# A change to a kernel

A Trainium2 kernel in raw Bass. Each change is traced through the code before it is run; then its result is given, and at the end why.

## The inputs

From the reference program:

~~~python
kernel_name = 'mk_vit_tower_d1_tok_img1024_r4_e47d9e'
~~~

The reference program's inputs, by name, type and shape:

~~~text
x: float32 [64, 3, 96, 96]
L0_tok_cls_token: float32 [1, 1, 256]
L0_tok_cls_pos_embedding: float32 [1, 1, 256]
L0_tok_ln1_g: float32 [768]
L0_tok_ln1_b: float32 [768]
L0_tok_W: float32 [768, 256]
L0_tok_bias: float32 [256]
L0_tok_ln2_g: float32 [256]
L0_tok_ln2_b: float32 [256]
L0_attn_Wqkv: float32 [256, 768]
L0_attn_bqkv: float32 [768]
L0_attn_Wout: float32 [256, 256]
L0_attn_bout: float32 [256]
L0_ffn_W1: float32 [1024, 256]
L0_ffn_b1: float32 [1024]
L0_ffn_W2: float32 [256, 1024]
L0_ffn_b2: float32 [256]
~~~

## The kernel

This version passes the check below. Parts that the changes do not touch are left out, as marked.

~~~python
from contextlib import ExitStack
import numpy as np
import concourse.bass as bass
from concourse import mybir
ALU = mybir.AluOpType
ACT = mybir.ActivationFunctionType
AX = mybir.AxisListType
F32 = mybir.dt.float32
BF16 = mybir.dt.bfloat16
B, CH, IMG, PS = 64, 3, 96, 16
HP = IMG // PS
TOK = HP * HP + 1
D = 256
NH, HD = 16, 16
F = 1024
PD = CH * PS * PS
KP = PD // 128
NT = B * TOK // 128
RL = B * TOK - 128 * NT
COLS = B * TOK
NP = B // 2
PW = 2 * TOK
K3 = 3 * TOK
# ... lines 24 to 30 stand in the diff
NW = F * D
def head_order():
    return [4 * r + 2 * c + e for c in range(2) for r in range(4) for e in range(2)]
def shape_constants():
    token = np.minimum(128 * np.arange(NT + 1)[None, :] + np.arange(128)[:, None], B * TOK - 1)
    pos = (token % TOK).astype(np.float32)
    inv = (1.0 / np.float32(10000.0) ** (np.arange(0, HD, 2, dtype=np.float32) / np.float32(HD))).astype(np.float32)
    ang = pos[:, :, None] * np.concatenate([inv, inv])
    cos, sin = np.cos(ang), np.sin(ang)
    sin[:, :, :HD // 2] *= -1
# ... lines 41 to 55 left out
FTAB = 128 + NH + 2 + 2 + 2 + TOK + D
NTAB = FTAB + 2 * (NT + 1) * HD
def live(t, n):
    return not isinstance(t, int) or 0 <= t < n
def steps(eng, body, first, last, end, begin=0):
    for s in range(begin, first):
        body(s, s % 2)
    with eng.Fori(first, last - 1, 2) as s:
        body(s, 0)
        body(s + 1, 1)
    for s in range(last, end):
        body(s, s % 2)
def vit_block(nc, a, out):
    with ExitStack() as ctx:
        def sb(name, shape, dt=F32):
            return ctx.enter_context(nc.sbuf_tensor(name, shape, dt))
        def sem(name):
            return ctx.enter_context(nc.semaphore(name))
        tab = sb("tab", [128, NTAB])
        ident = tab[:, 0:128]
        vmask_o, pmask_o = 128, 128 + NH
# ... lines 77 to 80 left out
        byp = sb("byp", [128, 2 * KP + 2])
        b1n, g1, b_v = byp[:, 0:KP], byp[:, KP:2 * KP], byp[:, 2 * KP:2 * KP + 2]
        wide = sb("wide", [128, 2 * D + F])
        g2, fb1, fb2 = wide[:, 0:D], wide[:, D:D + F], wide[:, D + F:2 * D + F]
        w_qk = sb("w_qk", [128, 2, 2 * D])
        w_v = sb("w_v", [128, 2, D])
        w_o = sb("w_o", [128, 2, D])
        w1t = sb("w1t", [128, 2, F], BF16)
        w2t = sb("w2t", [128, 8, D], BF16)
        pos_rows = sb("pos_rows", [K3, 5 * D], BF16)
        PE_ROWS, C_ROWS, QK_ROWS, O_ROWS = (0, D), (D, 2 * D), (2 * D, 4 * D), (4 * D, 5 * D)
        hot = sb("hot", [K3, COLS], BF16)
        onesf = sb("onesf", [128, 128])
        ones_c = sb("ones_c", [128, 1])
        nhalf = sb("nhalf", [128, 1])
        less_magic = sb("less_magic", [128, 1])
        identb = sb("identb", [128, 128], BF16)
        wabs = sb("wabs", [128, 2])
        wsc = sb("wsc", [128, 2])
# ... lines 100 to 107 stand in the diff
                n = int(np.prod(shape)) // (2 if dt == BF16 else 1)
                part = region[:, at:at + n]
                at += n
                if dt == BF16:
                    part = part.bitcast(BF16)
                if len(shape) > 1:
                    names = "abc"[:len(shape)]
                    sizes = {k: int(z) for k, z in zip(names, shape)}
                    part = part.rearrange(f"p ({' '.join(names)}) -> p {' '.join(names)}", **sizes)
                made.append(part)
            assert at <= region.shape[1], (at, region.shape)
            return made
        early = qkT[:, :, :].rearrange("p m c -> p (m c)")
        w_raw, offs, brow, bhi, bres, bmid = carve(early, [
            ([KP, D], F32), ([7 * D], F32), ([2 * D], F32), ([5 * D], BF16), ([5 * D], F32), ([5 * D], BF16)])
        cls0, cls1, b2n, bfix, qko = (offs[0:K3, a * D:b * D] for a, b in ((0, 1), (1, 2), (2, 3), (3, 4), (4, 7)))
        pix = ximg[:, :, :].rearrange("p t n -> p (t n)")
        GPX = 6 * PD
        w1, w2 = carve(pix[:, 0:GPX], [([2, F], F32), ([8, D], F32)])
        hd0, hd1, fq0, fq1, n2T0, n2T1 = carve(pix[:, 0:GPX], [
# ... lines 128 to 137 stand in the diff
            "cset crow bmix b_hi b_res b_mid b_done wg_done hot_done "
# ... lines 139 to 146 stand in the diff
        ).split()
        S = {n: sem(n) for n in names}
        ld_x = [sem(f"ld_x{t}") for t in range(NT + 1)]
        def cols(canvas, t, n):
            return canvas[:, :, bass.ds(128 * t, n)]
        def spread_row(v, n, parts=128):
            return bass.AP(v.tensor, v.offset, [[0, parts], [1, n]])
        def two(name, shape, dt=F32):
            return [sb(f"{name}{u}", shape, dt) for u in range(2)]
        xn = two("xn", [128, PD])
        xT = two("xT", [128, KP, 128])
        st = two("st", [128, 4, 6])
        mv = two("mv", [128, 4, 2])
# ... lines 160 to 165 stand in the diff
        qr = two("qr", [128, 2 * D])
        def rows(t):
            return RL if isinstance(t, int) and t == NT else 128
        def war(eng, s, t, behind=2):
            if not isinstance(t, int) or t >= behind:
                eng.wait_ge(S[s], t - behind + 1)
        def apart(eng, s, n):
            eng.wait_ge(s, n)
            eng.sem_inc(S["apart"], 1)
        ps_xT = bass.AP(ps, 0, [[4096, 128], [128, KP], [1, 128]])
        def ps_y(u):
# ... lines 177 to 199 stand in the diff
        def _(sp):
            def load_x(t):
                n = rows(t)
                sp.dma_start(ximg[0:n, t, :], a["x"][128 * t:128 * t + n, :]).then_inc(ld_x[t], 16)
            w_rows = a["W"].rearrange("(k p) n -> p k n", p=128)
            load_x(0)
            sp.dma_start(w_raw[:, 0:3, :], w_rows[:, 0:3, :]).then_inc(S["ld_w"], 16)
            sp.dma_start(offs[0:48, :], spread_row(a["offsets"], 7 * D, 48)).then_inc(S["ld_offs"], 16)
# ... lines 208 to 220 stand in the diff
                n = rows(t)
                sp.dma_start(flat_out[128 * t:128 * t + n, :], ob[t % 2][0:n, :]).then_inc(S[f"stored{t % 2}"], 16)
            sp.wait_ge(S["stored0"], 16 * (NT // 2 + 1))
            sp.wait_ge(S["stored1"], 16 * (NT // 2))
        @block.tensor
        def _(pe):
            pe.wait_ge(S["ld_w"], 32)
            pe.wait_ge(S["ld_byp"], 16)
            for k in range(KP):
                mm = pe.matmul(ps[0:K3, 6, 0:D], bass.AP(byp, k, [[2 * KP + 2, 128], [0, K3]]), w_raw[:, k, :],
# ... lines 231 to 236 stand in the diff
            def turn_pixels(t):
                pe.wait_ge(S["x_norm"], t + 1)
                war(pe, "x_evac", t, 1)
                n = rows(t)
                for k in range(KP):
                    mm = pe.transpose(ps_xT[:, k, 0:n], xn[t % 2][0:n, 128 * k:128 * k + 128], ident[0:n, 0:n])
                mm.then_inc(S["x_turned"], 1)
            def patch_product(t):
                pe.wait_ge(S["x_evac"], t + 1)
                war(pe, "y_mid", t)
                if t == 0:
                    pe.wait_ge(S["wg_done"], 1)
                n, dst = rows(t), ps_y(t % 2)
                for k in range(KP):
                    pe.matmul(dst[0:n, :], xT[t % 2][:, k, 0:n], w_in[:, k, :], start=(k == 0), stop=False)
                if t == 0:
                    pe.wait_ge(S["hot_done"], 1)
                    pe.wait_ge(S["b_done"], 1)
                add_rows(dst[0:n, :], t, C_ROWS).then_inc(S["y_ready"], 1)
# ... lines 256 to 264 stand in the diff
                mm.then_inc(S["h_turned"], 1)
            def qk_product(t):
                pe.wait_ge(S["h_canvas"], t + 1)
                war(pe, "qk_rot", t, 1)
                if t == 0:
                    pe.wait_ge(S["ld_qk"], 16)
# ... lines 271 to 277 stand in the diff
                war(pe, "qk_canvas", t, 1)
                n = rows(t)
                for k in range(4):
                    mm = pe.transpose(ps_qkT[:, k, 0:n], qr[t % 2][0:n, 128 * k:128 * k + 128], ident[0:n, 0:n])
                mm.then_inc(S["qk_turned"], 1)
            def patch_step(s):
# ... lines 284 to 287 left out
                if live(s - 1, NT + 1):
                    patch_product(s - 1)
                if live(s, NT + 1):
# ... lines 291 to 298 stand in the diff
            pe.wait_ge(S["x_evac"], NT + 1)
# ... lines 300 to 387 stand in the diff
                pe.wait_ge(S["g_stage"], t + 1)
                war(pe, "r_sum", t, 1)
                n = rows(t)
                for k in range(2):
                    pe.matmul(ps_z[0:n, :], aS[u][:, k, 0:n], w_o[:, k, :], start=(k == 0), stop=False)
                add_rows(ps_z[0:n, :], t, O_ROWS).then_inc(S["z_ready"], 1)
            def turn_n(t, u):
                pe.wait_ge(S["r_q"], t + 1)
                war(pe, "n_evac", t, 1)
                n = rows(t)
                for k in range(2):
                    mm = pe.transpose(ps_nT[:, k, 0:n], nq[u][0:n, 128 * k:128 * k + 128], identb[0:n, 0:n])
                mm.then_inc(S["n_turned"], 1)
            def up(t, u):
# ... lines 402 to 404 left out
                for j in range(2):
                    for k in range(2):
                        mm = pe.matmul(ps_f(u)[0:n, 512 * j:512 * j + 512], nT[u][:, k, 0:n],
                                       w1t[:, k, 512 * j:512 * j + 512], start=(k == 0), stop=(k == 1))
                mm.then_inc(S["f_ready"], 1)
            def turn_hidden(t, u):
# ... lines 411 to 413 left out
                for k in range(8):
                    mm = pe.transpose(ps_n2T[:, k, 0:n], fq[u][0:n, 128 * k:128 * k + 128], identb[0:n, 0:n])
                mm.then_inc(S["f_turned"], 1)
            def down(t, u):
# ... lines 418 to 420 left out
                for k in range(8):
                    mm = pe.matmul(ps_e[0:n, :], n2T[u][:, k, 0:n], w2t[:, k, :], start=(k == 0), stop=(k == 7))
                mm.then_inc(S["e_ready"], 1)
            def ffn_step(s, u):
# ... lines 425 to 429 left out
                    out_product(s, u)
                if live(s - 2, NT + 1):
                    turn_n(s - 2, u)
# ... lines 433 to 440 stand in the diff
            v.memset(onesf[:, :], 1.0)
            v.memset(ones_c[:, :], 1.0)
            v.memset(less_magic[:, :], -MAGIC)
            v.memset(nhalf[:, :], -0.5).then_inc(S["cset"], 1)
            def htile(t):
                return h[:, :, :].rearrange("p t d -> p (t d)")[:, bass.ds(D * t, D)]
# ... lines 447 to 476 left out
            def y_centre(t):
                n = rows(t)
                v.scalar_tensor_tensor(out=ymid[t % 2][0:n, :], in0=ps_y(t % 2)[0:n, :], scalar=mv[t % 2][0:n, 1, 0:1],
                                       in1=g2[0:n, :], op0=ALU.subtract, op1=ALU.mult).then_inc(S["y_mid"], 1)
            def h_first(t):
# ... lines 482 to 485 left out
                v.scalar_tensor_tensor(out=h[0:n, t, :], in0=ymid[t % 2][0:n, :], scalar=rs[t % 2][0:n, 1:2],
                                       in1=ps_pos[0:n, :], op0=ALU.mult, op1=ALU.add).then_inc(S["h_ready"], 1)
# ... lines 488 to 511 left out
            v.wait_ge(S["ld_offs"], 32)
            v.tensor_tensor(cls0, cls0, cls1, ALU.add).then_inc(S["bmix"], 1)
            v.scalar_tensor_tensor(out=b2n, in0=b2n, scalar=tcol(patch_o), in1=tab[0:K3, pe_o:pe_o + D],
                                   op0=ALU.mult, op1=ALU.add).then_inc(S["bmix"], 1)
            v.wait_ge(S["crow"], 1)
            v.tensor_tensor(bfix, ps[0:K3, 6, 0:D], bfix, ALU.add).then_inc(S["bmix"], 1)
            v.wait_ge(S["bmix"], 2)
            v.scalar_tensor_tensor(out=brow[0:K3, 0:D], in0=cls0, scalar=tcol(cls_o), in1=b2n,
                                   op0=ALU.mult, op1=ALU.add).then_inc(S["bmix"], 1)
            v.wait_ge(S["bmix"], 3)
            v.tensor_scalar(brow[0:K3, D:2 * D], bfix, tcol(patch_o), None, ALU.mult).then_inc(S["bmix"], 1)
            v.wait_ge(S["b_hi"], 1)
# ... lines 524 to 529 stand in the diff
            def rotate_cos(t):
                u = t % 2
                v.wait_ge(S["qk_ready"], t + 1)
                war(v, "qk_sum", t)
                n = rows(t)
                cosb = bass.AP(tab, cos_o + HD * t, [[NTAB, n], [0, nh], [1, HD]])
                v.tensor_tensor(qa[u][0:n, :].rearrange("p (h d) -> p h d", d=HD),
                                ps_qk[0:n, :].rearrange("p (h d) -> p h d", d=HD), cosb, ALU.mult)
            def rotate_sin(t):
# ... lines 539 to 542 left out
                v.tensor_tensor(qb[u][0:n, :].rearrange("p (h a i) -> p h a i", a=2, i=HD // 2), turned, sinb,
                                ALU.mult).then_inc(S["qk_rot"], 1)
# ... lines 545 to 573 left out
            leave_out(pos_rows[:, qo], bmid[0:K3, qo], 1, bres[0:K3, qo]).then_inc(S["b_done"], 1)
# ... lines 575 to 577 left out
            v.tensor_scalar(wsc[:, :], ps_w, 1.0 / NW, EPS, ALU.mult, ALU.max).then_inc(S["w_sc"], 1)
            v.wait_ge(S["w_sc"], 1)
            v.reciprocal(wrc[:, :], wsc[:, :]).then_inc(S["w_rc"], 1)
            def ternary(i, wf, wt):
                v.wait_ge(S["w_rc"], 1)
                v.tensor_scalar(wf[:, :, :], wf[:, :, :], wrc[:, i:i + 1], MAGIC, ALU.mult, ALU.add
# ... lines 584 to 586 left out
                v.tensor_scalar(wf[:, :, :], wf[:, :, :], -MAGIC, -1.0, ALU.add, ALU.max).then_inc(S["w_q"], 1)
                yield
                v.wait_ge(S["w_q"], 2 * i + 2)
                v.tensor_scalar(wt[:, :, :], wf[:, :, :], 1.0, None, ALU.min).then_inc(S["w_done"], 1)
                yield
            for _ in ternary(0, w1, w1t):
# ... lines 593 to 645 stand in the diff
                v.tensor_tensor(htile(t)[0:n], ps_z[0:n, :], htile(t)[0:n], ALU.add).then_inc(S["r_sum"], 1)
                yield
                apart(v, S["r_sum"], t + 1)
# ... lines 649 to 654 left out
                v.tensor_scalar(rs[u][0:n, 3:4], mv[u][0:n, 3, 1:2], EPS, None, ALU.add).then_inc(S["r_var"], 1)
                yield
            def normalise_tokens(t, u):
                v.wait_ge(S["r_rstd"], t + 1)
                n = rows(t)
                v.tensor_scalar(hn[u][0:n, :], htile(t)[0:n], mv[u][0:n, 3, 0:1], rs[u][0:n, 3:4],
                                ALU.subtract, ALU.mult).then_inc(S["r_norm"], 1)
            def quantise(x, i, src, dst, t, u, before, free=None):
# ... lines 663 to 674 left out
                v.reciprocal(sc[u][0:n, c + 2:c + 3], sc[u][0:n, c + 1:c + 2]).then_inc(S[f"{x}_rc"], 1)
# ... lines 676 to 686 left out
                v.tensor_scalar(dst[0:n, :], src[0:n, :], -MAGIC, None, ALU.add).then_inc(S[f"{x}_q"], 1)
                yield
            def finish(t, u):
# ... lines 690 to 695 left out
                v.scalar_tensor_tensor(out=ob[u][0:n, :], in0=ps_e[0:n, :], scalar=sc[u][0:n, 7:8],
                                       in1=htile(t)[0:n], op0=ALU.mult, op1=ALU.add).then_inc(S["e_out"], 1)
# ... lines 698 to 711 left out
        def _(act):
            act.dma_start(byp[:], a["by_partition"]).then_inc(S["ld_byp"], 16)
            act.dma_start(tab[:, 0:FTAB], a["table"][:, 0:FTAB]).then_inc(S["ld_tab"], 16)
            act.dma_start(w_raw[:, 3:6, :], a["W"].rearrange("(k p) n -> p k n", p=128)[:, 3:6, :]).then_inc(S["ld_w"], 16)
            act.dma_start(offs[48:112, :], spread_row(a["offsets"], 7 * D, 64)).then_inc(S["ld_offs"], 16)
            act.dma_start(wide[:, :], spread_row(a["rows"], 2 * D + F)).then_inc(S["ld_wide"], 16)
            act.dma_start(tab[:, FTAB:NTAB], a["table"][:, FTAB:NTAB]).then_inc(S["ld_rot"], 16)
            act.preload_act_table(ACT.Exp)
            def pixels_normal(t):
# ... lines 721 to 724 left out
                act.activation(xn[t % 2][0:n, :], ximg[0:n, t, :], ACT.Identity, bias=nmr[t % 2][0:n, 0:1],
                               scale=rs[t % 2][0:n, 0:1]).then_inc(S["x_norm"], 1)
            def pixels_out(t):
                act.wait_ge(S["x_turned"], t + 1)
                war(act, "y_ready", t)
                n = rows(t)
                act.activation(xT[t % 2][:, :, 0:n], ps_xT[:, :, 0:n], ACT.Copy).then_inc(S["x_evac"], 1)
            def h_normal(t):
                act.wait_ge(S["h_nmr"], t + 1)
                war(act, "h_turned", t)
                n = rows(t)
                act.activation(hn[t % 2][0:n, :], h[0:n, t, :], ACT.Identity, bias=nmr[t % 2][0:n, 1:2],
# ... lines 737 to 754 stand in the diff
                    qk_out(s - 6)
                if live(s, NT + 1):
                    pixels_out(s)
# ... lines 758 to 760 left out
            for k in range(KP):
                ins = act.activation(w_in[:, k, :], w_raw[:, k, :], ACT.Copy, scale=g1[:, k:k + 1])
            ins.then_inc(S["wg_done"], 1)
            pixels_out(0)
            qo, py = slice(2 * D, 5 * D), slice(0, 2 * D)
            act.wait_ge(S["bmix"], 5)
# ... lines 767 to 773 stand in the diff
            for s in range(1, NT - 2):
                patch_step(s)
            act.wait_ge(S["ld_f1"], 16)
            act.activation(w1t[:, :, :], w1[:, :, :], ACT.Abs, accum_out=wabs[:, 0:1]).then_inc(S["w_abs"], 1)
            patch_step(NT - 2)
            act.wait_ge(S["ld_f2"], 16)
# ... lines 780 to 819 stand in the diff
                war(act, "f_ready", t)
                n = rows(t)
                act.activation(nT[u][:, :, 0:n], ps_nT[:, :, 0:n], ACT.Copy).then_inc(S["n_evac"], 1)
            def hidden_scaled(t, u):
                act.wait_ge(S["f_ready"], t + 1)
                act.wait_ge(S["r_dsc"], t + 1)
                war(act, "f_q", t)
                n = rows(t)
                act.activation(hd[u][0:n, :], ps_f(u)[0:n, :], ACT.Copy, scale=sc[u][0:n, 3:4]
# ... lines 829 to 839 left out
            def hidden_out(t, u):
# ... lines 841 to 843 left out
                act.activation(n2T[u][:, :, 0:n], ps_n2T[:, :, 0:n], ACT.Copy).then_inc(S["f_evac"], 1)
# ... lines 845 to 853 left out
                if live(s - 2, NT + 1):
                    n_out(s - 2, u)
            steps(act, ffn_step, F_FIRST, F_LAST, NT + 6)
# ... lines 857 to 862 stand in the diff
                pool.tensor_tensor(rs[u][0:n, i:i + 1], rs[u][0:n, i:i + 1], nhalf[0:n, :], ALU.pow
                                   ).then_inc(S[done], 1)
            def add_rotated(t):
                u = t % 2
                pool.wait_ge(S["qk_rot"], t + 1)
                war(pool, "qk_turned", t)
                n = rows(t)
                pool.tensor_tensor(qr[u][0:n, :], qa[u][0:n, :], qb[u][0:n, :], ALU.add).then_inc(S["qk_sum"], 1)
            def shift(i, c, t, ready, done):
                pool.wait_ge(S[ready], t + 1)
                n = rows(t)
                pool.tensor_scalar(nmr[t % 2][0:n, i:i + 1], mv[t % 2][0:n, c, 0:1], rs[t % 2][0:n, c:c + 1], -1.0,
                                   ALU.mult, ALU.mult).then_inc(S[done], 1)
# ... lines 876 to 888 left out
            pool.wait_ge(S["ld_tab"], 16)
            pool.tensor_scalar(hot[:, :].rearrange("p (b t) -> p b t", t=TOK),
                               bass.AP(tab, hot_o, [[NTAB, K3], [0, B], [1, TOK]]), 1.0, None, ALU.mult
# ... lines 892 to 919 stand in the diff
                n = rows(t)
                if isinstance(t, int) and t < F_FIRST:
                    pool.wait_ge(S["o_canvas"], min(NP, (128 * t + 127) // PW + 1) if t < 2 else NP)
                pool.tensor_tensor(aS[u][:, :, 0:n], qkT[:, 0:2, bass.ds(128 * t, n)],
                                   bass.AP(ones_c, 0, [[1, 128], [0, 2], [0, n]]), ALU.mult
                                   ).then_inc(S["g_stage"], 1)
            def add_down_offset(t, u):
# ... lines 927 to 929 left out
                pool.tensor_tensor(ht, ht, fb2[0:n, :], ALU.add).then_inc(S["r_bias"], 1)
            def add_up_offset(t, u):
                pool.wait_ge(S["f_scaled"], t + 1)
                n = rows(t)
                pool.tensor_tensor(hd[u][0:n, :], hd[u][0:n, :], fb1[0:n, :], ALU.add).then_inc(S["f_bias"], 1)
# ... lines 935 to 983 left out
~~~

## The check

Each version is built for the chip and then run in the instruction-level simulator with its race detector on. The run must end, and the outputs must be finite and agree with the reference within bounds. A version can fail by a data race, a semaphore race, a deadlock, NaN or inf, wrong values, a read of memory that it has not written, or a refusal by the build. The simulator fills memory that was never written with NaN and refuses most reads of bytes that still belong to an earlier tile. The race detector takes semaphore waits and drains, with what follows from them, as order. Queue order serves between TensorE's matmuls and transposes, except in the row-tile case below; on another engine it does not order a compute instruction's write after an earlier compute instruction's read, whatever the distance. It also counts as data races, when nothing orders them, two engines on one PSUM bank and 32-partition quadrant, reads included; two matmuls from different row tiles of one tiling mode into one bank and quadrant; and two Pool instructions in which different Q7 cores both read or both write the same 16 partitions, the cores being counted from each operand's start partition. A wait on an engine's compute instruction covers its earlier compute instructions. Most reads of SBUF or PSUM bytes last written under another tensor's name are refused, padding included.

## Change 1, to the kernel above

~~~diff
--- before.py
+++ after.py
@@ -24,7 +24,8 @@
 SPAN = 64 + TOK
 V3 = 3 * TOK
 VW = HD + 1
-HG = 6
+HC = NH // 2
+VROW = 2 * HC * VW
 EPS = 1e-5
 MAGIC = 12582912.0
 QB = 127.0
@@ -100,8 +101,8 @@
         wrc = sb("wrc", [128, 2])
         ximg = sb("ximg", [128, NT + 1, PD])
         h = sb("h", [128, NT + 1, D])
-        hnT = sb("hnT", [128, 2, COLS])
-        qkT = sb("qkT", [128, 4, COLS])
+        qkT = sb("qkT", [128, 6, COLS])
+        vsc = nc.dram_tensor("vsc", (COLS + 16, VROW), F32, kind="Internal").ap()
         def carve(region, layout):
             at, made = 0, []
             for shape, dt in layout:
@@ -128,10 +129,11 @@
             ([F], F32), ([F], F32), ([F], BF16), ([F], BF16), ([8, 128], BF16), ([8, 128], BF16)])
         hd, fq, n2T = (hd0, hd1), (fq0, fq1), (n2T0, n2T1)
         later = carve(pix[:, GPX:NT * PD], 2 * [
-            ([2, PW], F32), ([2, 2, PW], F32), ([NH], F32), ([NH * TOK], F32), ([HG, 128], F32), ([2, 2, V3], F32),
-            ([2, NH * VW], F32), ([NH], F32), ([D], F32),
-            ([2, 128], F32), ([D], BF16), ([2, 128], BF16), ([8], F32), ([D], F32)])
-        qst, kst, mx, pr, pT, vds, vbd, rec, at, aS, nq, nT, sc, ob = zip(later[:14], later[14:])
+            ([NH, 64], F32), ([HC, 2, TOK], F32), ([NH], F32), ([NH], F32),
+            ([2, 128], F32), ([D], BF16), ([2, 128], BF16), ([8], F32), ([D], F32)]
+            + 4 * [([2, 2, HC * VW], F32)] + 4 * [([D], F32)])
+        pr, pT, mx, rec, aS, nq, nT, sc, ob = zip(later[:9], later[9:18])
+        vb, at = later[18:22], later[22:26]
         ps = ctx.enter_context(nc.psum_tensor("ps", [128, 8, 512], F32))
         names = (
             "apart ld_tab ld_rot ld_w ld_byp ld_offs ld_wide ld_qk ld_v ld_o ld_f1 ld_f2 "
@@ -139,8 +141,9 @@
             "x_stat x_aggr x_var x_rstd x_nmr x_norm x_turned x_evac y_ready pos_ready y_stat y_aggr y_var y_rstd y_mid h_ready "
             "h_stat h_aggr h_var h_rstd h_nmr h_norm h_turned h_canvas qk_ready qk_rot qk_sum qk_turned qk_canvas "
             "w_abs w_tot w_sc w_rc w_q w_done "
-            "a_init a_stage s_ready s_max s_sub s_exp p_turned bank5 p5_evac p_evac v_evac v_turned v_block "
-            "o_ready o_rec o_norm o_canvas "
+            "orow v_ready v_evac v_ones v_stored0 v_stored1 v_zero vb0 vb1 vb2 vb3 "
+            "a_init s_ready s_max s_sub s_exp p_turned4 p_turned5 p_evac4 p_evac5 "
+            "o_ready o_rec o_norm o_turned4 o_turned5 o_canvas4 o_canvas "
             "g_stage z_ready r_sum r_stat r_aggr r_var r_rstd r_norm r_amax r_xs r_rc r_dsc r_rnd r_q r_bias n_turned "
             "n_evac f_ready f_scaled f_bias f_gelu f_amax f_xs f_rc f_dsc f_rnd f_q f_turned f_evac e_ready e_out "
             "stored0 stored1"
@@ -160,6 +163,8 @@
         rs = two("rs", [128, 4])
         nmr = two("nmr", [128, 2])
         ymid = two("ymid", [128, D])
+        hnT = two("hnT", [128, 2, 128])
+        vt = two("vt", [128, 2, HC, VW])
         hn = two("hn", [128, D])
         qa = two("qa", [128, 2 * D])
         qb = two("qb", [128, 2 * D])
@@ -177,23 +182,26 @@
             return ps[:, (2, 7)[u], 0:D]
         ps_pos = ps[:, 3, 0:D]
         ps_hT = ps[:, 4, 0:D].rearrange("p (k c) -> p k c", k=2)
+        ps_v = ps[:, 4, D:2 * D]
         ps_qk = ps[:, 5, :]
         ps_qkT = ps[:, 6, :].rearrange("p (k c) -> p k c", k=4)
-        ps_s = bass.AP(ps, 0, [[4096, 128], [512, 4], [TOK, 4], [1, TOK]])
-        ps_pT = ps[:, 4, 0:5 * SPAN].rearrange("p (g c) -> p g c", c=SPAN)
-        ps_p5 = ps[:, 5, 0:SPAN]
-        ps_aT = ps[:, 5, 128:128 + 2 * SPAN].rearrange("p (m c) -> p m c", m=2)
-        ps_v = ps[:, 5, 352:352 + 2 * PW].rearrange("p (m c) -> p m c", m=2)
-        ps_vT = ps[:, 6, :]
+        ps_s = bass.AP(ps, 0, [[4096, SPAN], [512, 4], [TOK, 4], [1, TOK]])
         ps_w = ps[:, 0, 0:2]
-        ps_o = ps[:, 7, 0:NH * VW].rearrange("p (h c) -> p h c", c=VW)
+        O_AT = 4 * SPAN
+        def ps_pT(b):
+            return bass.AP(ps, 512 * b, [[4096, SPAN], [SPAN, 4], [64, 2], [1, TOK]])
+        def ps_aT(b):
+            return bass.AP(ps, 512 * b + O_AT, [[4096, 128], [64, 2], [1, TOK]])
+        def ps_o(u):
+            return ps[0:SPAN, 6 + u, 0:NH * VW].rearrange("p (h c) -> p h c", c=VW)
+        def tiles_of(p):
+            return (PW * p + PW - 1) // 128 + 1
         ps_z = ps[:, 0, 0:D]
         ps_nT = ps[:, 1, 0:128].bitcast(BF16).rearrange("p (k c) -> p k c", k=2)
         def ps_f(u):
             return bass.AP(ps, 1024 + 1024 * u, [[4096, 128], [1, F]])
         ps_n2T = ps[:, 6, :].bitcast(BF16).rearrange("p (k c) -> p k c", k=8)
         ps_e = ps[:, 7, 0:D]
-        A_FIRST, A_LAST = 6, NP
         F_FIRST, F_LAST = 8, NT
         block = ctx.enter_context(nc.Block())
         @block.sync
@@ -208,13 +216,35 @@
             load_x(1)
             sp.dma_start(w_qk[:], a["Wqk"].rearrange("(k p) n -> p k n", p=128)).then_inc(S["ld_qk"], 16)
             load_x(2)
-            for t in range(3, NT + 1):
+            sp.dma_start(w_o[:], a["Wo"].rearrange("(k p) n -> p k n", p=128)).then_inc(S["ld_o"], 16)
+            load_x(3)
+            sp.dma_start(w_v[:], a["Wv"].rearrange("(k p) n -> p k n", p=128)).then_inc(S["ld_v"], 16)
+            for t in range(4, NT + 1):
                 load_x(t)
-            sp.dma_start(w_v[:], a["Wv"].rearrange("(k p) n -> p k n", p=128)).then_inc(S["ld_v"], 16)
-            sp.dma_start(w_o[:], a["Wo"].rearrange("(k p) n -> p k n", p=128)).then_inc(S["ld_o"], 16)
-            sp.wait_ge(S["x_norm"], 6)
-            sp.dma_start(w1[:], a["W1"].rearrange("(k p) n -> p k n", p=128)).then_inc(S["ld_f1"], 16)
-            sp.dma_start(w2[:], a["W2"].rearrange("(k p) n -> p k n", p=128)).then_inc(S["ld_f2"], 16)
+            def store_values(t):
+                n = 128 if t < NT else RL + 16
+                sp.wait_ge(S["v_evac"], t + 1)
+                sp.dma_start(vsc[128 * t:128 * t + n, :], vt[t % 2][0:n, :, :, :].rearrange("p e g c -> p (e g c)")
+                             ).then_inc(S[f"v_stored{t % 2}"], 16)
+            def load_values(p):
+                if p < 4:
+                    sp.wait_ge(S["v_zero"], 1)
+                else:
+                    sp.wait_ge(S["o_ready"], p - 3)
+                for e in range(2):
+                    src = bass.AP(vsc.tensor, PW * p * VROW + e * HC * VW,
+                                  [[VROW, 48], [TOK * VROW, 2], [1, HC * VW]])
+                    sp.dma_start(vb[p % 4][64 * e:64 * e + 48, :, e, :], src).then_inc(S[f"vb{p % 4}"], 16)
+            for t in range(NT + 1):
+                store_values(t)
+                if t == 3:
+                    sp.wait_ge(S["x_norm"], 6)
+                    sp.dma_start(w1[:], a["W1"].rearrange("(k p) n -> p k n", p=128)).then_inc(S["ld_f1"], 16)
+                    sp.dma_start(w2[:], a["W2"].rearrange("(k p) n -> p k n", p=128)).then_inc(S["ld_f2"], 16)
+            sp.wait_ge(S["v_stored0"], 16 * (NT // 2 + 1))
+            sp.wait_ge(S["v_stored1"], 16 * (NT // 2))
+            for p in range(NP):
+                load_values(p)
             flat_out = out.rearrange("b t d -> (b t) d")
             for t in range(NT + 1):
                 sp.wait_ge(S["e_out"], t + 1)
@@ -231,6 +261,12 @@
                                start=(k == 0), stop=(k == KP - 1))
             mm.then_inc(S["crow"], 1)
             pe.wait_ge(S["ld_tab"], 16)
+            def out_offset():
+                pe.wait_ge(S["ld_o"], 16)
+                for k in range(2):
+                    mm = pe.matmul(ps[0:K3, 5, 0:D], bass.AP(byp, 2 * KP + k, [[2 * KP + 2, 128], [0, K3]]),
+                                   w_o[:, k, :], start=(k == 0), stop=(k == 1))
+                mm.then_inc(S["orow"], 1)
             def add_rows(dst, t, which, only=False):
                 a0, a1 = which
                 return pe.matmul(dst, hot[:, bass.ds(128 * t, rows(t))], pos_rows[:, a0:a1], start=only, stop=True)
@@ -256,9 +292,19 @@
             def position_rows(t):
                 war(pe, "h_ready", t, 1)
                 add_rows(ps_pos[0:rows(t), :], t, PE_ROWS, only=True).then_inc(S["pos_ready"], 1)
+            def value_product(t):
+                pe.wait_ge(S["h_canvas"], t + 1)
+                war(pe, "v_evac", t, 1)
+                if t == 0:
+                    pe.wait_ge(S["ld_v"], 16)
+                n = rows(t)
+                for k in range(2):
+                    mm = pe.matmul(ps_v[0:n, :], hnT[t % 2][:, k, 0:n], w_v[:, k, :], start=(k == 0), stop=(k == 1))
+                mm.then_inc(S["v_ready"], 1)
             def turn_h(t):
                 pe.wait_ge(S["h_norm"], t + 1)
                 war(pe, "h_canvas", t, 1)
+                war(pe, "v_evac", t, 2)
                 n = rows(t)
                 for k in range(2):
                     mm = pe.transpose(ps_hT[:, k, 0:n], hn[t % 2][0:n, 128 * k:128 * k + 128], ident[0:n, 0:n])
@@ -271,7 +317,7 @@
                     pe.wait_ge(S["b_done"], 2)
                 n = rows(t)
                 for k in range(2):
-                    pe.matmul(ps_qk[0:n, :], hnT[:, k, 128 * t:128 * t + n], w_qk[:, k, :], start=(k == 0), stop=False)
+                    pe.matmul(ps_qk[0:n, :], hnT[t % 2][:, k, 0:n], w_qk[:, k, :], start=(k == 0), stop=False)
                 add_rows(ps_qk[0:n, :], t, QK_ROWS).then_inc(S["qk_ready"], 1)
             def turn_qk(t):
                 pe.wait_ge(S["qk_sum"], t + 1)
@@ -291,8 +337,11 @@
                     turn_pixels(s)
                 if live(s - 4, NT + 1):
                     qk_product(s - 4)
+                    value_product(s - 4)
                 if live(s - 3, NT + 1):
                     turn_h(s - 3)
+                if s == 1:
+                    out_offset()
             for s in range(NT + 2):
                 patch_step(s)
             pe.wait_ge(S["w_abs"], 2)
@@ -300,88 +349,68 @@
             pe.matmul(ps_w, onesf[:, :], wabs[:, :], start=True, stop=True).then_inc(S["w_tot"], 1)
             for s in range(NT + 2, NT + 5):
                 patch_step(s)
-            def scores(p, u):
-                pe.wait_ge(S["a_stage"], p + 1)
+            def scores(p):
+                pe.wait_ge(S["qk_canvas"], tiles_of(p))
                 war(pe, "s_sub", p, 1)
                 for c in range(2):
                     for r in range(4):
                         for i in range(2):
-                            lhs = qst[u][32 * r:32 * r + 32, c, TOK * i:TOK * i + TOK]
-                            rhs = kst[u][32 * r:32 * r + 32, :, c, TOK * i:TOK * i + TOK]
-                            o0 = 2 * TOK * c
-                            dst = ps[64 * i:64 * i + TOK, r, o0:o0 + 2 * TOK].rearrange("p (e t) -> p e t", e=2)
-                            mm = pe.matmul(dst, lhs, rhs, start=True, stop=True)
+                            at0 = PW * p + TOK * i
+                            rhs = bass.AP(qkT, qkT[32 * r:32 * r + 32, 2 + c, at0:at0 + TOK].offset,
+                                          [[6 * COLS, 32], [2 * COLS, 2], [1, TOK]])
+                            dst = ps[64 * i:64 * i + TOK, r, 2 * TOK * c:2 * TOK * c + 2 * TOK]
+                            mm = pe.matmul(dst.rearrange("p (e t) -> p e t", e=2),
+                                           qkT[32 * r:32 * r + 32, c, at0:at0 + TOK], rhs, start=True, stop=True)
                 mm.then_inc(S["s_ready"], 1)
-            def values(p, u):
-                for m in range(2):
-                    for k in range(2):
-                        mm = pe.matmul(ps_v[:, m, :], w_v[:, k, 128 * m:128 * m + 128],
-                                       hnT[:, k, bass.ds(PW * p, PW)], start=(k == 0), stop=(k == 1))
-                return mm
-            def turn_probs(p, u):
+            def turn_probs(p, b):
                 pe.wait_ge(S["s_exp"], p + 1)
-                war(pe, "p_evac", p, 1)
-                for g in range(HG - 1):
-                    mm = pe.transpose(ps_pT[0:V3, g, :], pr[u][0:SPAN, V3 * g:V3 * g + V3], ident[0:SPAN, 0:SPAN])
-                mm.then_inc(S["p_turned"], 1)
-            def turn_last_probs(p, u):
-                return pe.transpose(ps_p5[0:TOK, :], pr[u][0:SPAN, V3 * (HG - 1):NH * TOK], ident[0:SPAN, 0:SPAN])
-            def turn_values(p, u):
-                pe.wait_ge(S["v_evac"], p + 1)
-                war(pe, "v_block", p, 1)
-                for i in range(2):
-                    for m in range(2):
-                        mm = pe.transpose(ps_vT[0:V3, D * i + 128 * m:D * i + 128 * m + 128], vds[u][:, m, i, :],
-                                          ident)
-                mm.then_inc(S["v_turned"], 1)
-            def attend(p, u):
-                pe.wait_ge(S["p_evac"], p + 1)
-                pe.wait_ge(S["v_block"], p + 1)
-                pe.wait_ge(S["p5_evac"], p + 1)
-                war(pe, "o_norm", p, 1)
-                for g in range(HG):
-                    n = 3 * VW if g < HG - 1 else VW
-                    k = V3 if g < HG - 1 else TOK
+                war(pe, f"p_evac{b}", p, 1)
+                for g in range(4):
+                    at0 = 2 * 64 * (4 * (b - 4) + g)
+                    flat = pr[p % 2][0:SPAN, :, :].rearrange("p h t -> p (h t)")
+                    mm = pe.transpose(ps[0:SPAN, b, SPAN * g:SPAN * g + SPAN], flat[:, at0:at0 + SPAN],
+                                      ident[0:SPAN, 0:SPAN])
+                mm.then_inc(S[f"p_turned{b}"], 1)
+            def turn_out(p, b):
+                pe.wait_ge(S["o_norm"], p + 1)
+                pe.wait_ge(S[f"p_evac{b}"], min(p + 2, NP))
+                war(pe, "o_canvas4" if b == 4 else "o_canvas", p, 1)
+                m = b - 4
+                pe.transpose(ps[:, b, O_AT:O_AT + SPAN], at[p % 4][0:SPAN, 128 * m:128 * m + 128],
+                             ident[0:SPAN, 0:SPAN]).then_inc(S[f"o_turned{b}"], 1)
+            def attend(p):
+                pe.wait_ge(S["p_evac4"], p + 1)
+                pe.wait_ge(S["p_evac5"], p + 1)
+                pe.wait_ge(S[f"vb{p % 4}"], 32 * (p // 4 + 1))
+                war(pe, "o_norm", p)
+                for g in range(HC):
                     for i in range(2):
-                        mm = pe.matmul(ps[64 * i:64 * i + TOK, 7, 3 * VW * g:3 * VW * g + n],
-                                       pT[u][0:k, g, 64 * i:64 * i + TOK],
-                                       vbd[u][0:k, i, 3 * VW * g:3 * VW * g + n], start=True, stop=True)
+                        rhs = vb[p % 4][0:SPAN, i, :, VW * g:VW * g + VW]
+                        dst = ps[64 * i:64 * i + TOK, 6 + p % 2, 2 * VW * g:2 * VW * g + 2 * VW]
+                        mm = pe.matmul(dst.rearrange("p (e c) -> p e c", e=2), pT[p % 2][0:SPAN, g, i, :], rhs,
+                                       start=True, stop=True)
                 mm.then_inc(S["o_ready"], 1)
-            def turn_out(p, u):
-                pe.wait_ge(S["o_norm"], p + 1)
-                for m in range(2):
-                    mm = pe.transpose(ps_aT[:, m, 0:SPAN], at[u][0:SPAN, 128 * m:128 * m + 128],
-                                      ident[0:SPAN, 0:SPAN])
-                return mm
-            def attention_step(s, u):
-                if live(s, NP) and not (isinstance(s, int) and s == 0):
-                    scores(s, u)
+            def attention_step(s):
+                if live(s, NP) and s > 0:
+                    scores(s)
+                if live(s - 3, NP):
+                    turn_out(s - 3, 5)
+                    turn_out(s - 3, 4)
+                if live(s - 2, NP):
+                    attend(s - 2)
                 if live(s - 1, NP):
-                    pe.wait_ge(S["v_evac"], s)
-                    pe.wait_ge(S["s_exp"], s)
-                if live(s - 2, NP):
-                    pe.wait_ge(S["p5_evac"], s - 1)
-                if live(s - 4, NP):
-                    pe.wait_ge(S["o_canvas"], s - 3)
-                if live(s, NP):
-                    mm = values(s, u)
-                if live(s - 1, NP):
-                    mm = turn_last_probs(s - 1, 1 - u)
-                if live(s - 3, NP):
-                    mm = turn_out(s - 3, 1 - u)
-                mm.then_inc(S["bank5"], 1)
-                if live(s - 1, NP):
-                    turn_probs(s - 1, 1 - u)
-                    turn_values(s - 1, 1 - u)
-                if live(s - 2, NP):
-                    attend(s - 2, u)
-            pe.wait_ge(S["a_init"], 2)
-            scores(0, 0)
+                    turn_probs(s - 1, 4)
+                    turn_probs(s - 1, 5)
+            pe.wait_ge(S["a_init"], 1)
+            scores(0)
             patch_step(NT + 5)
             patch_step(NT + 6)
-            pe.wait_ge(S["ld_v"], 16)
             pe.wait_ge(S["qk_canvas"], NT + 1)
-            steps(pe, attention_step, A_FIRST, A_LAST, NP + 1)
+            pe.wait_ge(S["v_evac"], NT + 1)
+            pe.wait_ge(S["qk_rot"], NT + 1)
+            pe.wait_ge(S["a_init"], 2)
+            for s in range(NP + 1):
+                attention_step(s)
             pe.wait_ge(S["ld_o"], 16)
             pe.wait_ge(S["w_done"], 2)
             def out_product(t, u):
@@ -433,8 +462,8 @@
                 if live(s - 5, NT + 1):
                     down(s - 5, 1 - u)
             ffn_step(0, 0)
-            attention_step(NP + 1, (NP + 1) % 2)
-            attention_step(NP + 2, (NP + 2) % 2)
+            attention_step(NP + 1)
+            attention_step(NP + 2)
             steps(pe, ffn_step, F_FIRST, F_LAST, NT + 6, begin=1)
         @block.vector
         def _(v):
@@ -524,6 +553,8 @@
             leave_out(bres[0:K3, py], bhi[0:K3, py], 0, brow[0:K3, :]).then_inc(S["b_res"], 1)
             v.wait_ge(S["b_mid"], 1)
             leave_out(pos_rows[:, py], bmid[0:K3, py], 1, bres[0:K3, py]).then_inc(S["b_done"], 1)
+            v.wait_ge(S["orow"], 1)
+            v.tensor_tensor(qko[:, 2 * D:3 * D], ps[0:K3, 5, 0:D], qko[:, 2 * D:3 * D], ALU.add).then_inc(S["bmix"], 1)
             v.wait_ge(S["b_hi"], 2)
             leave_out(bres[0:K3, qo], bhi[0:K3, qo], 0, qko).then_inc(S["b_res"], 1)
             nh = 2 * NH
@@ -593,53 +624,43 @@
                 pass
             patch_step(NT + 3)
             patch_step(NT + 4)
-            v.memset(ps[:, 0:4, :], 1.0)
-            v.memset(ps[:, 7, :], 1.0)
-            for u in range(2):
-                v.tensor_copy(vbd[u][:, :, :].rearrange("p i (h c) -> p i h c", c=VW)[:, :, :, HD],
-                              tab[:, vmask_o:vmask_o + NH].unsqueeze(1).to_broadcast([128, 2, NH])
-                              ).then_inc(S["a_init"], 1)
+            v.memset(ps[:, 0:4, 0:4 * TOK], 1.0).then_inc(S["a_init"], 1)
             patch_step(NT + 5)
             v.tensor_copy(identb[:, :], ident).then_inc(S["cset"], 1)
-            def soften(p, u):
+            def soften(p):
+                u = p % 2
                 v.wait_ge(S["s_ready"], p + 1)
-                v.tensor_reduce(mx[u][:, :].rearrange("p (r h) -> p r h", r=4), ps_s, AX.X, ALU.max
+                v.tensor_reduce(mx[u][0:SPAN, :].rearrange("p (r h) -> p r h", r=4), ps_s, AX.X, ALU.max
                                 ).then_inc(S["s_max"], 1)
                 v.wait_ge(S["s_max"], p + 1)
-                war(v, "p_turned", p)
-                v.tensor_tensor(pr[u][:, :].rearrange("p (r h t) -> p r h t", r=4, h=4), ps_s,
-                                mx[u][:, :].rearrange("p (r h) -> p r h", r=4).unsqueeze(3)
-                                .to_broadcast([128, 4, 4, TOK]), ALU.subtract).then_inc(S["s_sub"], 1)
-            def place_values(p, u):
-                v.wait_ge(S["v_turned"], p + 1)
-                war(v, "o_ready", p)
-                m = tab[0:V3, vmask_o:vmask_o + NH]
-                v.tensor_tensor(vbd[u][0:V3, :, :].rearrange("p i (h c) -> p i h c", c=VW)[:, :, :, 0:HD],
-                                ps_vT[0:V3, :].rearrange("p (i h c) -> p i h c", i=2, c=HD),
-                                bass.AP(m.tensor, m.offset, [[NTAB, V3], [0, 2], [1, NH], [0, HD]]), ALU.mult
-                                ).then_inc(S["v_block"], 1)
-            def normalise(p, u):
+                war(v, "p_turned5", p)
+                v.tensor_tensor(pr[u][0:SPAN, :, 0:TOK].rearrange("p (r h) t -> p r h t", r=4), ps_s,
+                                mx[u][0:SPAN, :].rearrange("p (r h) -> p r h", r=4).unsqueeze(3)
+                                .to_broadcast([SPAN, 4, 4, TOK]), ALU.subtract).then_inc(S["s_sub"], 1)
+            def normalise(p):
+                u = p % 2
                 v.wait_ge(S["o_ready"], p + 1)
-                v.reciprocal(rec[u][:, :].unsqueeze(2), ps_o[:, :, HD:VW]).then_inc(S["o_rec"], 1)
+                v.reciprocal(rec[u][0:SPAN, :].unsqueeze(2), ps_o(u)[:, :, HD:VW]).then_inc(S["o_rec"], 1)
                 v.wait_ge(S["o_rec"], p + 1)
-                if not isinstance(p, int) or p >= 2:
-                    v.wait_ge(S["bank5"], p + 2)
-                v.tensor_tensor(at[u][:, :].rearrange("p (h c) -> p h c", c=HD), ps_o[:, :, 0:HD],
-                                rec[u][:, :].unsqueeze(2).to_broadcast([128, NH, HD]), ALU.mult
+                war(v, "o_turned4", p, 4)
+                war(v, "o_turned5", p, 4)
+                v.tensor_tensor(at[p % 4][0:SPAN, :].rearrange("p (h c) -> p h c", c=HD), ps_o(u)[:, :, 0:HD],
+                                rec[u][0:SPAN, :].unsqueeze(2).to_broadcast([SPAN, NH, HD]), ALU.mult
                                 ).then_inc(S["o_norm"], 1)
-            def attention_step(s, u):
+            def attention_step(s):
+                if live(s - 3, NP):
+                    normalise(s - 3)
                 if live(s, NP):
-                    soften(s, u)
-                if live(s - 1, NP):
-                    place_values(s - 1, 1 - u)
-                if live(s - 2, NP):
-                    normalise(s - 2, u)
+                    soften(s)
+            v.wait_ge(S["v_zero"], 1)
+            attention_step(0)
+            v.wait_ge(S["qk_canvas"], NT + 1)
+            v.memset(ps[:, 6:8, 0:NH * VW], 1.0).then_inc(S["a_init"], 1)
             pieces = ternary(1, w2, w2t)
-            for s in range(5):
-                attention_step(s, s % 2)
-                if s >= 2:
+            for s in range(1, NP + 3):
+                attention_step(s)
+                if 2 <= s < 5:
                     next(pieces)
-            steps(v, attention_step, A_FIRST, A_LAST, NP + 2, begin=5)
             def residual(t, u):
                 n = rows(t)
                 v.wait_ge(S["z_ready"], t + 1)
@@ -737,18 +758,38 @@
                                scale=rs[t % 2][0:n, 2:3]).then_inc(S["h_norm"], 1)
             def h_out(t):
                 act.wait_ge(S["h_turned"], t + 1)
-                to_canvas(hnT, ps_hT, t, "h_canvas")
-            def to_canvas(canvas, src, t, done):
-                n = rows(t)
-                act.activation(cols(canvas, t, n), src[:, :, 0:n], ACT.Copy).then_inc(S[done], 1)
+                war(act, "v_ready", t)
+                n = rows(t)
+                act.activation(hnT[t % 2][:, :, 0:n], ps_hT[:, :, 0:n], ACT.Copy).then_inc(S["h_canvas"], 1)
+            def values_out(t):
+                act.wait_ge(S["v_ready"], t + 1)
+                act.wait_ge(S["h_turned"], min(t + 2, NT + 1))
+                if t < 2:
+                    act.wait_ge(S["v_ones"], 1)
+                else:
+                    act.wait_ge(S[f"v_stored{t % 2}"], 16 * (t // 2))
+                n = rows(t)
+                act.activation(vt[t % 2][0:n, :, :, 0:HD],
+                               ps_v[0:n, :].rearrange("p (g e d) -> p e g d", e=2, d=HD), ACT.Copy
+                               ).then_inc(S["v_evac"], 1)
             def qk_out(t):
                 act.wait_ge(S["qk_turned"], t + 1)
-                to_canvas(qkT, ps_qkT, t, "qk_canvas")
+                if t == 0:
+                    act.wait_ge(S["b_done"], 2)
+                n = rows(t)
+                at0 = 128 * t
+                act.activation(qkT[:, 0:2, at0:at0 + n], ps_qkT[:, 0:2, 0:n], ACT.Copy)
+                for e in range(2):
+                    ins = act.activation(qkT[:, 2 + 2 * e:4 + 2 * e, at0:at0 + n], ps_qkT[:, 2:4, 0:n], ACT.Copy,
+                                         scale=tab[:, pmask_o + e:pmask_o + e + 1])
+                ins.then_inc(S["qk_canvas"], 1)
             def patch_step(s):
                 if live(s, NT + 1):
                     pixels_normal(s)
                 if live(s - 4, NT + 1):
                     h_out(s - 4)
+                if live(s - 5, NT + 1):
+                    values_out(s - 5)
                 if live(s - 3, NT + 1):
                     h_normal(s - 3)
                 if live(s - 6, NT + 1):
@@ -767,7 +808,7 @@
             act.activation(bhi[0:K3, py], brow[0:K3, :], ACT.Copy).then_inc(S["b_hi"], 1)
             act.wait_ge(S["b_res"], 1)
             act.activation(bmid[0:K3, py], bres[0:K3, py], ACT.Copy).then_inc(S["b_mid"], 1)
-            act.wait_ge(S["ld_offs"], 32)
+            act.wait_ge(S["bmix"], 6)
             act.activation(bhi[0:K3, qo], qko, ACT.Copy).then_inc(S["b_hi"], 1)
             act.wait_ge(S["b_res"], 2)
             act.activation(bmid[0:K3, qo], bres[0:K3, qo], ACT.Copy).then_inc(S["b_mid"], 1)
@@ -780,40 +821,32 @@
             act.activation(w2t[:, :, :], w2[:, :, :], ACT.Abs, accum_out=wabs[:, 1:2]).then_inc(S["w_abs"], 1)
             for s in range(NT - 1, NT + 7):
                 patch_step(s)
-            def values_out(p, u):
-                war(act, "v_turned", p)
-                for m in range(2):
-                    src = ps_v[:, m, :]
-                    src = bass.AP(src.tensor, src.offset, [[4096, 128], [TOK, 2], [0, 3], [1, TOK]])
-                    ins = act.activation(vds[u][:, m, :, :].rearrange("p i (r t) -> p i r t", r=3), src, ACT.Identity,
-                                         bias=b_v[:, m:m + 1])
-                ins.then_inc(S["v_evac"], 1)
-            def last_probs_out(p, u):
+            def attended_out(p, b):
+                act.wait_ge(S[f"o_turned{b}"], p + 1)
+                act.wait_ge(S[f"p_turned{b}"], min(p + 3, NP))
+                at0 = PW * p
+                act.activation(qkT[:, b - 4, at0:at0 + PW].rearrange("p (i t) -> p i t", i=2), ps_aT(b), ACT.Copy
+                               ).then_inc(S["o_canvas4" if b == 4 else "o_canvas"], 1)
+            def probs_out(p, b):
+                act.wait_ge(S[f"p_turned{b}"], p + 1)
                 war(act, "o_ready", p)
-                act.activation(pT[u][0:TOK, HG - 1, 0:SPAN], ps_p5[0:TOK, :], ACT.Copy).then_inc(S["p5_evac"], 1)
-            def probs_out(p, u):
-                act.wait_ge(S["p_turned"], p + 1)
-                act.activation(pT[u][0:V3, 0:HG - 1, 0:SPAN], ps_pT[0:V3], ACT.Copy).then_inc(S["p_evac"], 1)
-            def exponentials(p, u):
+                g0 = 4 * (b - 4)
+                act.activation(pT[p % 2][0:SPAN, g0:g0 + 4, :, :], ps_pT(b), ACT.Copy).then_inc(S[f"p_evac{b}"], 1)
+            def exponentials(p):
                 act.wait_ge(S["s_sub"], p + 1)
-                act.activation(pr[u][:, :], pr[u][:, :], ACT.Exp, scale=HD ** -0.5).then_inc(S["s_exp"], 1)
-            def attended_out(p, u):
-                dst = qkT[:, 0:2, bass.ds(PW * p, PW)].rearrange("p m (i t) -> p m i t", i=2)
-                src = bass.AP(ps, 5 * 512 + 128, [[4096, 128], [SPAN, 2], [64, 2], [1, TOK]])
-                act.activation(dst, src, ACT.Copy).then_inc(S["o_canvas"], 1)
-            def attention_step(s, u):
-                act.wait_ge(S["bank5"], s + 1)
+                x = pr[p % 2][0:SPAN, :, 0:TOK]
+                act.activation(x, x, ACT.Exp, scale=HD ** -0.5).then_inc(S["s_exp"], 1)
+            def attention_step(s):
+                if live(s - 3, NP):
+                    attended_out(s - 3, 4)
+                    attended_out(s - 3, 5)
+                if live(s - 1, NP):
+                    probs_out(s - 1, 4)
+                    probs_out(s - 1, 5)
                 if live(s, NP):
-                    values_out(s, u)
-                if live(s - 1, NP):
-                    last_probs_out(s - 1, 1 - u)
-                if live(s - 3, NP):
-                    attended_out(s - 3, 1 - u)
-                if live(s - 1, NP):
-                    probs_out(s - 1, 1 - u)
-                if live(s, NP):
-                    exponentials(s, u)
-            steps(act, attention_step, A_FIRST, A_LAST, NP + 3)
+                    exponentials(s)
+            for s in range(NP + 3):
+                attention_step(s)
             act.preload_act_table(ACT.Gelu)
             def n_out(t, u):
                 act.wait_ge(S["n_turned"], t + 1)
@@ -857,6 +890,9 @@
         @block.gpsimd
         def _(pool):
             pool.wait_ge(S["cset"], 1)
+            for u in range(2):
+                ins = pool.memset(vt[u][:, :, :, :], 1.0)
+            ins.then_inc(S["v_ones"], 1)
             def inverse_root(i, t, u, ready, done):
                 pool.wait_ge(S[ready], t + 1)
                 n = rows(t)
@@ -892,28 +928,14 @@
                                ).then_inc(S["hot_done"], 1)
             for s in range(NT + 4):
                 patch_step(s)
-            def stage_pair(p, u):
-                if isinstance(p, int) and p < 2:
-                    pool.wait_ge(S["x_norm"], NT)
-                    pool.wait_ge(S["qk_canvas"], 2)
-                war(pool, "s_ready", p)
-                pool.tensor_tensor(qst[u][:, :, :], qkT[:, 0:2, bass.ds(PW * p, PW)],
-                                   bass.AP(ones_c, 0, [[1, 128], [0, 2], [0, PW]]), ALU.mult)
-                kc = qkT[:, 2:4, bass.ds(PW * p, PW)]
-                m = tab[:, pmask_o:pmask_o + 2]
-                for e in range(2):
-                    ins = pool.tensor_tensor(kst[u][:, e, :, :], kc,
-                                             bass.AP(m.tensor, m.offset + e, [[NTAB, 128], [0, 2], [0, PW]]), ALU.mult)
-                ins.then_inc(S["a_stage"], 1)
-            def stage_step(s, u):
-                if live(s, NP):
-                    stage_pair(s, u)
-            stage_step(0, 0)
-            stage_step(1, 1)
+            pool.wait_ge(S["x_norm"], NT)
+            for u in range(4):
+                pool.memset(vb[u][:, :, :, :], 0.0)
+            for u in range(2):
+                ins = pool.memset(pr[u][:, :, :], 0.0)
+            ins.then_inc(S["v_zero"], 1)
             patch_step(NT + 4)
             patch_step(NT + 5)
-            pool.wait_ge(S["qk_canvas"], NT + 1)
-            steps(pool, stage_step, A_FIRST, A_LAST, NP, begin=2)
             pool.wait_ge(S["ld_wide"], 16)
             def gather(t, u):
                 war(pool, "z_ready", t)
~~~

### Trace

1. The hunks in order.
   - Constants: `HG` goes; `HC` = 8 and `VROW` = 272 arrive.
   - Buffers: the `hnT` canvas goes, `qkT` grows to 6 planes, and DRAM `vsc` [2384, 272] is new.
   - Carve: new `pr`, `pT`, four `vb`, four `at`.
   - Semaphores: `orow`, `v_*`, `vb0..3`, and split `p_*`/`o_*` names.
   - Small tiles: `hnT` two, `vt` two.
   - PSUM views: `ps_v` in bank 4, `ps_pT`/`ps_aT` in banks 4 and 5, `ps_o` in banks 6 and 7.
   - Sync: `store_values`, `load_values`, and load order.
   - Tensor: `out_offset`, `value_product`, `turn_h` wait, new attention.
   - Vector: the `orow` add, memsets, `soften`, `normalise`.
   - Scalar: `values_out`, `qk_out` masks, `bmix` wait 5 to 6 stage, new attention.
   - Pool: memsets of `vt`, `vb` and `pr`; staging removed.

2. Numbers: TOK = 37, NT = 18, RL = 64, COLS = 2368, NP = 32, PW = 74, SPAN = 101, K3 = 111.
   The later carve has 18·768 − 4608 = 9216 words. One set of nine is 1024+592+16+16+256+128+128+8+256 = 2424, so two sets take 4848. Four `vb` take 2176 and four `at` take 1024. The total of 8048 fits.
   The early carve ends at 6400 words of 14208.

3. Is SBUF full? `hnT` loses 18944 B and `qkT` gains 18944 B. The small tiles add 2048 + 2176 = 4224 B.
   Printed tensors: `tab` 4204, `byp` 56, `wide` 6144, `w_qk` 4096, `w_v`+`w_o` 4096, `w1t`+`w2t` 8192, `pos_rows` 2560, `hot` 4736, small constants about 830, `ximg` 58368, `h` 19456, `qkT` 56832, `xn`+`xT` 12288, statistics about 304, `ymid`+`hnT`+`hn` 6144, `vt` 2176, `qa`+`qb`+`qr` 12288. That is about 202770 B.
   `w_in` is declared out of sight. Its use needs [6, 256] fp32, 6144 B, which gives about 208910 B. The Trainium skill (SBUF page) gives about 208 KiB usable, 212992 B. About 4 KB remain, so no refusal appears here.

4. Does `vsc` stay in bounds? The last store is t = 18 with n = 80, rows 2304 to 2383, exactly the end. The source `vt[0][64:80]` was written by tile 16 and by the `vt` memset.
   The last load reads up to row 74·31 + 37 + 47 = 2378. In bounds.

5. Do surplus rows 37..47 of `vb` spoil the sum? `pr` is zeroed over all 64 columns per head and `soften` writes only `0:TOK`. Transposed rows 37..63 are therefore zero, and the surplus rows are finite. They contribute nothing. Column 16 of each head stays 1.0 from `ins = pool.memset(vt[u][:, :, :, :], 1.0)`, which gives the denominator.

6. Head order: scores for (r, c, e) land at `pr` head 4r+2c+e, so pair g = 2r+c. `ps_v` is viewed as `(g e d)`, head 2g+e. These agree.
   Dropping `b_v` is balanced by adding `b_v`·`w_o` to the O third of `qko`, since normalised weights sum to one.

7. Next, the startup chain for that new offset. On Vector, `bmix` reaches 5 through the existing five increments. Then:
   `v.wait_ge(S["orow"], 1)` and `v.tensor_tensor(qko[:, 2 * D:3 * D], ...).then_inc(S["bmix"], 1)` give the sixth.
   The first `b_done` comes before that wait, so `patch_product(0)` on Tensor can pass `pe.wait_ge(S["b_done"], 1)`.

8. Who raises `orow`? Only `out_offset`, called at the end of Tensor's `patch_step(1)` by `if s == 1: out_offset()`. In that step the order is: left-out lines, `patch_product(0)`, `turn_pixels(1)`, then (s−4 and s−3 not live) `out_offset()`.
   `turn_pixels(1)` begins with `pe.wait_ge(S["x_norm"], t + 1)`, so it needs `x_norm` ≥ 2.

9. Who raises `x_norm` to 2? `pixels_normal` on Scalar, once per tile. Scalar's `patch_step(s)` starts with `pixels_normal(s)`, and tile 1 is handled in `for s in range(1, NT - 2): patch_step(s)`.
   Before that loop, Scalar's queue has `pixels_out(0)`, `act.wait_ge(S["bmix"], 5)`, the `py` copies, then the new `act.wait_ge(S["bmix"], 6)`, the `bhi` copy, `act.wait_ge(S["b_res"], 2)` and the `bmid` copy.
   Those seven lines of the hunk are directly followed by the loop.

10. Could tile 1 be normalised earlier, in left-out lines 758 to 760? `patch_step(1)` calls `pixels_normal(1)` unconditionally, and its increment is printed. An extra call would make `x_norm` run one ahead of every `t + 1` wait in the passing code. The three lines have to cover tile 0, whose `pixels_out(0)` follows them. The printed counting therefore puts the second increment in `patch_step(1)`.

11. The queues at that point:
    - Tensor stands at `x_norm` ≥ 2 with value 1.
    - Scalar stands at `bmix` ≥ 6 with value 5.
    - Vector stands at `orow` ≥ 1 with value 0.
    Tensor needs Scalar, Scalar needs Vector, and Vector needs `out_offset`, which is behind Tensor's own wait. Could Tensor run `out_offset` early? The Trainium skill (TensorE page) allows only LDWEIGHTS to be pulled ahead; matmuls stay in program order. A printed wait in the stream holds them. The cycle is closed.

12. Did the old code have it? There Scalar waited `ld_offs` ≥ 32, met by two DMAs with no dependence on Tensor. The edge from Scalar to Vector to Tensor is new.
    The load for `out_offset` is not the trouble: `ld_o` is issued on Sync after `load_x(2)` without a wait.

13. Remaining places, briefly. Scalar's added wait `b_done` ≥ 2 in `qk_out(0)` is already implied by `qk_turned`, because `qk_product(0)` waits for it. Bank 5 at `out_offset` would be read by Vector before `qk_product(0)`, which waits `b_done` ≥ 2.
    `turn_out` spans columns 404 to 505 of a 512-column bank. Attention is never reached, so its orders cannot be met first.
    Before the stall the new accesses are the `vt` memsets on separate buffers and the loads of `w_o` and `w_v` into own tensors. No race shows there.

14. Weighing: layout, bounds and arithmetic hold in the places traced. The three-engine cycle at tile 1 depends on no timing and comes before any attention work. The forecast is a stop with Tensor on `x_norm`, Scalar on `bmix` and Vector on `orow`. The only reserve is the three unseen Scalar lines.

Verdict before the run: it deadlocks (chance of passing: 4 in 100).

### Result

The version deadlocked.

~~~text
DeadlockException: Deadlock detected!
simulate(): machine quiescent with 21 timeline(s) still parked — deadlock:
  core 0 I-285: parked on SemWait { wait: SyncWait { sync_type: semaphore, id: 126, ant_name: Some("x_norm"), wait_mode: sem_ge_imm, wait_value: Some(2), wait_reg: None }, receive_overhead_ns: 12 }
  core 0 I-3305: parked on SemWait { wait: SyncWait { sync_type: semaphore, id: 156, ant_name: Some("orow"), wait_mode: sem_ge_imm, wait_value: Some(1), wait_reg: None }, receive_overhead_ns: 7 }
  core 0 I-4752: parked on SemWait { wait: SyncWait { sync_type: semaphore, id: 114, ant_name: Some("bmix"), wait_mode: sem_ge_imm, wait_value: Some(6), wait_reg: None }, receive_overhead_ns: 8 }
  core 0 I-5779: parked on SemWait { wait: SyncWait { sync_type: semaphore, id: 123, ant_name: Some("x_var"), wait_mode: sem_ge_imm, wait_value: Some(2), wait_reg: None }, receive_overhead_ns: 35 }
[cut]
~~~

## Trying a fix

Step 11 of the trace found it: I-285 waits for `x_norm` 2, I-3305 for `orow` 1 and I-4752 for `bmix` 6; the message is cut after `x_var` 2. `out_offset()` must precede `turn_pixels(1)`; ending Tensor's step 0 with it keeps the offset.

~~~diff
--- before.py
+++ after.py
@@ -341,5 +341,5 @@
                 if live(s - 3, NT + 1):
                     turn_h(s - 3)
-                if s == 1:
+                if s == 0:
                     out_offset()
             for s in range(NT + 2):
~~~

After `turn_pixels(0)`, `out_offset` waits only for `ld_o`, so `orow`, the sixth `bmix` and then `x_norm` 2 can follow. Bank 5 stays free until `qk_product(0)`, which waits for `b_done` 2, and `ld_byp` was awaited earlier. The risk is a second fault in the attention that the stop hid; its bank 4 to 7 waits, `vb` counts and last-pair limits hold when recounted, but left-out lines leave some doubt. Chance of passing: 83 in 100.

The patched version passed the check.

The pass confirms that calling `out_offset()` at the end of Tensor's step 0 breaks the ring, and that the attention and feed-forward work behind it meets the check; the patched version was not run on a chip. It cures the fault and keeps all of the change. It adds no wait, but Tensor's later matmuls now stand behind the wait for `ld_o` one step sooner. Moving only Scalar's `bmix` wait later would likely not be enough. The fourth parked wait shows that `x_var` never reached 2, and Vector, which likely raises it in left-out lines, would still stand at `orow`. No run tested the other hunks alone.

## Why change 1 failed

The deciding rule is the code's own: a wait holds everything behind it in its engine's stream, so an increment that stands behind a wait cannot serve that wait, directly or through other engines.

Before the change, Scalar waited at this place for `ld_offs`, which DMAs alone raise, and Vector had no wait for `orow`; neither engine's startup stood behind `out_offset`. Tile 0's normalisation has to precede `pixels_out(0)`, likely in left-out lines.

The Trainium skill's page on hangs names an unsatisfiable set of semaphore waits as a cause, so a chip would be expected to hang too; not run.

The trace in hindsight. The forecast was right. Steps 8, 9 and 11 decided it, and they hold. Step 1 words one change loosely: the diff replaces Scalar's wait for `ld_offs` ≥ 32 by `bmix` ≥ 6, while the wait for `bmix` ≥ 5 stays, as steps 9 and 12 have it. The sums recount: 8048 words of 9216, last load row 2378 against a store ending at 2383. Step 3 leaned on an unseen `w_in`, and steps 9 and 10 on left-out Scalar lines. The result settles that tile 1 was not normalised earlier, and that the build accepted the kernel. The fourth parked queue, which waits for `x_var` 2, was not named in the trace. It points to a second ring: tile 1's variance likely stands behind Vector's new `orow` wait, and `x_norm` 2 likely needs it, though the lines that would show both are left out. The layout and arithmetic of attention in steps 4 to 6 were not reached by the failing run; the patched version keeps them and passed.

To carry over. When a wait on another engine's result is added, or takes the place of one that only DMAs satisfied, walk each queue in program order up to the instruction that produces it. Check that nothing ahead of that producer needs work standing behind the new wait, directly or through other engines, and do so for every new wait.
